# A change to a kernel

A Trainium2 kernel in raw Bass. Each change is traced through the code before it is run; then its result is given, and at the end why.

## The inputs

From the reference program:

~~~python
kernel_name = 'mk_prb_d1_jaxref_r2_8f5806'
_drawn_inputs = setup_inputs
def setup_inputs(seed: int=0):
    np.random.seed(seed)
    _w = jnp.asarray
    def _L0_attn_setup():
        import jax, jax.numpy as jnp
        import numpy as np
        D_MODEL = 512
        N_HEADS = 64
        D_HEAD = D_MODEL // N_HEADS
        B = 2
        S = 1024
        def _xavier(key, fan):
            lim = np.sqrt(6.0 / (2 * fan)).astype(np.float32)
            return jax.random.uniform(key, (fan, fan), dtype=jnp.float32, minval=-lim, maxval=lim)
        key = jax.random.key(seed)
        ks = jax.random.split(key, 9)
        blim = 1.0 / np.sqrt(D_MODEL)
        def bias(k):
            return jax.random.uniform(k, (D_MODEL,), dtype=jnp.float32, minval=-blim, maxval=blim)
        return {'x': jax.random.normal(ks[0], (B, S, D_MODEL), dtype=jnp.float32), 'Wq': _xavier(ks[1], D_MODEL), 'bq': bias(ks[2]), 'Wk': _xavier(ks[3], D_MODEL), 'bk': bias(ks[4]), 'Wv': _xavier(ks[5], D_MODEL), 'bv': bias(ks[6]), 'Wo': _xavier(ks[7], D_MODEL), 'bo': jnp.zeros((D_MODEL,), dtype=jnp.float32), 'beta': jnp.zeros((1,), dtype=jnp.float32)}
    _L0_attn_in = _L0_attn_setup()
    def _L0_ffn_setup():
        import jax, jax.numpy as jnp
        import numpy as np
        FP8_MAX = 448.0
        key = jax.random.key(seed)
        k_x, k_w, k_b = jax.random.split(key, 3)
        B, S, IN, OUT = (4, 4096, 512, 512)
        x = jax.random.normal(k_x, (B, S, IN), dtype=jnp.float32)
        w_fp32 = jax.random.normal(k_w, (OUT, IN), dtype=jnp.float32)
        weight_fp8 = w_fp32.astype(jnp.float8_e4m3fn).astype(jnp.float32)
        bias = jax.random.normal(k_b, (OUT,), dtype=jnp.float32)
        input_scale = jnp.ones((1,), dtype=jnp.float32)
        weight_scale = jnp.ones((1,), dtype=jnp.float32)
        return {'x': x, 'weight_fp8': weight_fp8, 'bias': bias, 'input_scale': input_scale, 'weight_scale': weight_scale}
    _L0_ffn_in = _L0_ffn_setup()
    _d = {'L0_attn_x': _L0_attn_in['x'], 'L0_attn_Wq': _L0_attn_in['Wq'], 'L0_attn_bq': _L0_attn_in['bq'], 'L0_attn_Wk': _L0_attn_in['Wk'], 'L0_attn_bk': _L0_attn_in['bk'], 'L0_attn_Wv': _L0_attn_in['Wv'], 'L0_attn_bv': _L0_attn_in['bv'], 'L0_attn_Wo': _L0_attn_in['Wo'], 'L0_attn_bo': _L0_attn_in['bo'], 'L0_attn_beta': _L0_attn_in['beta'], 'L0_ffn_weight_fp8': _L0_ffn_in['weight_fp8'], 'L0_ffn_bias': _L0_ffn_in['bias'], 'L0_ffn_input_scale': _L0_ffn_in['input_scale'], 'L0_ffn_weight_scale': _L0_ffn_in['weight_scale']}
    _x0 = _d['L0_attn_x']
    _d['L0_attn_x'] = jax.random.normal(jax.random.fold_in(jax.random.key(seed), 1), (4, 2048, 512), dtype=_x0.dtype)
    del _x0
    return _d
def setup_inputs(seed=0):
    import zlib
    import numpy as np
    out = dict(_drawn_inputs(seed))
    spreads = {'L0_attn_bo': (0.0, 0.8)}
    factors = {'L0_attn_Wq': 8.0,
     'L0_attn_bq': 24.819,
     'L0_attn_Wk': 8.0,
     'L0_attn_bk': 27.858,
     'L0_attn_Wv': 8.0,
     'L0_attn_bv': 8.0,
     'L0_attn_Wo': 8.0}
    for name, (base, spread) in spreads.items():
        noise = np.random.default_rng([zlib.crc32(name.encode()), seed]).standard_normal(out[name].shape)
        drawn = base * np.exp(spread * noise) if base else spread * noise
        out[name] = jnp.asarray(drawn.astype(out[name].dtype))
    for name, factor in factors.items():
        out[name] = (out[name] * factor).astype(out[name].dtype)
    return out
~~~

## The kernel

This version passes the check below. Parts that the changes do not touch are left out, as marked.

~~~python
from contextlib import ExitStack
import numpy as np
import concourse.bass as bass
import concourse.mybir as mybir
F32 = mybir.dt.float32
F16 = mybir.dt.float16
I32 = mybir.dt.int32
ALU = mybir.AluOpType
ACT = mybir.ActivationFunctionType
AX = mybir.AxisListType
P = 128
SEQS = 4
TOK = P // SEQS
LEN = 2048
DM = 512
HEADS = 64
DH = DM // HEADS
J = 4
# ... lines 19 to 24 stand in the diff
LOOP_END = 60
SLOTS = 4
VW = DH + 1
GW = SEQS * VW
EPS = 1e-5
# ... lines 30 to 37 left out
MATRICES = 5
MQ, MK, MV, MO, MF = range(MATRICES)
C_ID = 0
C_HEAD = C_ID + P
C_SEQ = C_HEAD + J
C_PAIR = C_SEQ + SEQS
C_TRI = C_PAIR + SP
C_ALL = C_TRI + TOK
class Step:
# ... lines 47 to 56 left out
    def parity(self):
# ... lines 58 to 62 left out
    def half(self):
# ... lines 64 to 67 left out
    def exists(self):
        return not isinstance(self.k, int) or 0 <= self.off < STEPS
    def after(self, n):
        return not isinstance(self.k, int) or self.off >= n
# ... lines 72 to 79 left out
def build(nc, x, wq, bq, wk, bk, wv, bv, wo, bo, beta, wf, bf, in_scale, w_scale, const, out):
    x_t = x.rearrange("b (t s) d -> t b s d", s=TOK)
    out_t = out.rearrange("b (t s) d -> t b s d", s=TOK)
    with ExitStack() as ctx:
        def sb(name, shape, dt=F32):
            return ctx.enter_context(nc.sbuf_tensor(name, shape, dt))
        def ps(name, cols):
            return ctx.enter_context(nc.psum_tensor(name, [P, cols], F32))
        def sem(name):
            return ctx.enter_context(nc.semaphore(name))
        cst = sb("cst", [P, C_ALL])
        ident = cst[:, C_ID:C_ID + P]
        head_mask = cst[:, C_HEAD:C_HEAD + J]
        seq_mask = cst[:, C_SEQ:C_SEQ + SEQS]
        pair_mask = cst[:, C_PAIR:C_PAIR + SP]
        tri = cst[:, C_TRI:C_TRI + TOK]
        w_hi = sb("w_hi", [P, MATRICES, KC, DM], F16)
        w_lo = sb("w_lo", [P, MATRICES, KC, DM], F16)
        w_own = [sb(f"w_own{n}", [P, KC, DM]) for n in range(3)]
        bias = sb("bias", [P, 5, DM])
        scal = sb("scal", [P, 3])
        amax = sb("amax", [P, MATRICES])
        amax_all = sb("amax_all", [P, MATRICES])
# ... lines 103 to 108 left out
        out_up, out_dn = sb("out_up", [P, 1]), sb("out_dn", [P, 1])
# ... lines 110 to 113 left out
        lo_sum, lo_total = sb("lo_sum", [P, 1]), sb("lo_total", [P, 1])
        top, top_row = sb("top", [P, 1]), sb("top_row", [P, P])
# ... lines 116 to 135 left out
        xq = sb("xq", [P, SLOTS, KC, P], F16)
        q_max = sb("q_max", [P, HEADS])
        k_max = sb("k_max", [P, HEADS])
        k_sum = sb("k_sum", [P, HEADS])
        q_shift = sb("q_shift", [P, DM])
        k_shift = sb("k_shift", [P, DM])
        q_e = sb("q_e", [P, DM])
# ... lines 143 to 154 stand in the diff
        st_run = sb("st_run", [P, SEQS // SP, G // J, SP, J, VW])
        st_pairs = sb("st_pairs", [P, 2, G, J, SP, VW])
        den_rec = sb("den_rec", [P, 2, G * SP])
        a_n = sb("a_n", [P, SEQS, G, DH])
        ah = sb("ah", [P, J, P], F16)
        al = sb("al", [P, J, P], F16)
# ... lines 161 to 182 stand in the diff
        amax_turned, top_spread, lo_turned = sem("amax_turned"), sem("top_spread"), sem("lo_turned")
        chain = sem("chain")
        mult_ready, beta_exped, in_inv_ready = sem("mult_ready"), sem("beta_exped"), sem("in_inv_ready")
        wo_ordered, lo_summed, lo_shared = sem("wo_ordered"), sem("lo_summed"), sem("lo_shared")
        wt_done, wh_ready, wl_ready = sem("wt_done"), sem("wh_ready"), sem("wl_ready")
        bias_ready, obias_ready = sem("bias_ready"), sem("obias_ready")
        primed, oseed_ready = sem("primed"), sem("oseed_ready")
        kseed_ready, qseed_ready = sem("kseed_ready"), sem("qseed_ready")
        bvT_done, bvh_ready, bvl_ready = sem("bvT_done"), sem("bvh_ready"), sem("bvl_ready")
        bvo_done, fold_ready = sem("bvo_done"), sem("fold_ready")
        x_loaded = [sem(f"x_loaded{n}") for n in range(SLOTS)]
        r_loaded = [sem("r_loaded0"), sem("r_loaded1")]
        stored = [sem("stored0"), sem("stored1")]
        stats_ready, mv_ready, rstd_ready = sem("stats_ready"), sem("mv_ready"), sem("rstd_ready")
        var_ready, half_ready, guess_ready = sem("var_ready"), sem("half_ready"), sem("guess_ready")
        newton_const = sem("newton_const")
        newton_steps = sem("newton_steps")
        xn_ready, xh_ready, xl_ready = sem("xn_ready"), sem("xh_ready"), sem("xl_ready")
        x_turned, xq_turned = sem("x_turned"), sem("xq_turned")
        y_ready, yexp_ready, magic_ready = sem("y_ready"), sem("yexp_ready"), sem("magic_ready")
        ysum_ready, yround_ready, xq_ready = sem("ysum_ready"), sem("yround_ready"), sem("xq_ready")
        q_done, k_done, v_done = sem("q_done"), sem("k_done"), sem("v_done")
        qmax_ready, qshift_ready, qe_ready = sem("qmax_ready"), sem("qshift_ready"), sem("qe_ready")
        kmax_ready, kshift_ready, ke_ready = sem("kmax_ready"), sem("kshift_ready"), sem("ke_ready")
# ... lines 207 to 213 stand in the diff
        strun_ready, stpairs_ready = sem("strun_ready"), sem("stpairs_ready")
        a_done, rec_ready, an_ready = sem("a_done"), sem("rec_ready"), sem("an_ready")
        aT_done, ah_ready, al_ready = sem("aT_done"), sem("ah_ready"), sem("al_ready")
        dve_waited, pe_waited = sem("dve_waited"), sem("pe_waited")
        f_done, o_done, o_ready = sem("f_done"), sem("o_done"), sem("o_ready")
# ... lines 219 to 230 left out
        def heads(ap):
            return ap.rearrange("p (h d) -> p h d", d=DH)
        def per_head(ap):
            return ap[:, :, None].to_broadcast([P, HEADS, DH])
        def flat(ap):
            return ap.rearrange("p c s -> p (c s)")
        @block.sync
        def _(sp):
            def load_x(t):
                if t.after(SLOTS):
                    sp.wait_ge(xn_ready, (t - SLOTS + 1).n)
                sp.dma_start(x_in[:, t.slot, :], x_t[t.n]).then_inc(x_loaded[t.slot], 16)
            def move_v(t):
                sp.wait_ge(vp_ready, (t + 1).n)
# ... lines 245 to 254 stand in the diff
                if t.after(2):
                    sp.wait_ge(v_done, (t - 1).n)
                sp.dma_start_transpose(xT[:, t.parity].rearrange("p h c s -> p (h c) s"),
                                       x_split[:, :, :].rearrange("p h d -> p (h d)")).then_inc(x_turned, 16)
            def turn_xq(t):
                sp.wait_ge(xq_ready, (t + 1).n)
                if t.after(SLOTS):
                    sp.wait_ge(f_done, (t - SLOTS + 1).n)
                sp.dma_start_transpose(xq[:, t.slot, :, :], xq_rows[:, :]).then_inc(xq_turned, 16)
            def body(i):
# ... lines 265 to 273 left out
                if t.exists():
                    sp.wait_ge(o_ready, (t + 1).n)
                    sp.dma_start(out_t[t.n], o_sb[:, t.parity, :]).then_inc(stored[t.parity], 16)
                if i.exists():
                    sp.dma_start(x_res[:, i.parity, :], x_t[i.n]).then_inc(r_loaded[i.parity], 16)
# ... lines 279 to 283 left out
            sp.dma_start(cst[:, :], const).then_inc(c_loaded, 16)
# ... lines 285 to 290 left out
            sp.wait_ge(v_cleared, 2)
            for i in range(STEPS + 2):
                body(Step(0, i))
            for n in range(2):
                sp.wait_ge(stored[n], 16 * (STEPS // 2))
        @block.gpsimd
        def _(pool):
            gp = nc.gpsimd
            gp.memset(three_halves[:, :], 1.5).then_inc(newton_const, 1)
            pool.wait_ge(newton_const, 1)
            def root(t):
# ... lines 302 to 305 left out
                for n in range(NEWTON):
                    done = t.half * (4 * NEWTON - 1) + 4 * n
                    sq, half, plus, nxt = (newton[:, n, c, :] for c in range(4))
# ... lines 309 to 336 left out
            def pair_values(t):
# ... lines 338 to 340 left out
                for c in range(SP):
                    last = gp.tensor_tensor(v_pairs[:, c].rearrange("p h w -> p (h w)"),
# ... lines 343 to 354 left out
            for n in range(2):
                gp.memset(v_groups[:, n], 0.0).then_inc(v_cleared, 1)
            gp.memset(st_pairs[:, 1].rearrange("p g j c w -> p (g j c w)"), 0.0).then_inc(st_cleared, 1)
# ... lines 358 to 370 left out
            gp.tensor_tensor(bias[:, 3, :], bias[:, 3, :], bias[:, 4, :], ALU.add).then_inc(obias_ready, 1)
            iterations(pool, body)
        @block.scalar
        def _(act):
            sc = nc.scalar
            act.wait_ge(m_loaded, 48)
            sc.activation(exp_beta[:, :], scal[:, 0:1], ACT.Exp).then_inc(beta_exped, 1)
            act.wait_ge(in_inv_ready, 1)
            def high_input(t):
# ... lines 380 to 382 left out
                sc.activation(x_split[:, 0, :], xn[:, :], ACT.Copy).then_inc(xh_ready, 1)
# ... lines 384 to 386 left out
                sc.activation(y[:, :], xn[:, :], ACT.Copy, scale=in_inv[:, :]).then_inc(y_ready, 1)
            def spread_state(t, seqs):
                to = (t + 1).parity
                if seqs[0] == 0:
                    act.wait_ge(strun_ready, (t + 1).n)
                    if t.after(1):
                        act.wait_ge(a_done, t.n)
                    else:
                        act.wait_ge(st_cleared, 1)
                for b in seqs:
                    for u in range(J):
                        last = sc.activation(st_pairs[TOK * b:TOK * (b + 1), to, u::J, :, b % SP, :],
                                             st_run[TOK * u:TOK * (u + 1), b // SP, :, b % SP, :, :],
                                             ACT.Copy)
                if seqs[-1] == SEQS - 1:
# ... lines 402 to 407 stand in the diff
                    act.wait_ge(kshift_ready, (i + 1).n)
                    if i.after(2):
                        act.wait_ge(state_done, (i - 1).n)
                        act.wait_ge(kT_ready, (i - 1).n)
# ... lines 412 to 453 stand in the diff
                        act.wait_ge(scores_done, (i - 1).n * 2)
                    for j in range(J):
                        last = sc.activation(q_heads[:, i.parity, :, j, :], qT[:, i.parity, :, :],
                                             ACT.Copy, scale=head_mask[:, j:j + 1])
                    last.then_inc(qheads_ready, 1)
                if (i - 1).exists() and i.exists():
                    spread_state(i - 1, range(SP))
            def high_parts(m):
                for c in range(KC):
                    n = turn.index(m) * KC + c
                    act.wait_ge(wt_done, n + 1)
                    sc.activation(w_hi[:, m, c, :], bank_of(n), ACT.Copy,
                                  scale=w_mult[:, m:m + 1]).then_inc(wh_ready, 1)
            def late_weights():
                act.wait_ge(w_loaded[MO], 16)
                for oc in range(KC):
                    last = sc.activation(wo_sorted[:, oc, :].rearrange("p (u h r) -> p u h r", u=J, h=2),
                                         w_nat[MO][:, oc, :].rearrange("p (h u r) -> p u h r", u=J, h=2),
                                         ACT.Copy)
                last.then_inc(wo_ordered, 1)
# ... lines 474 to 476 left out
                act.wait_ge(wl_ready, chunks - KC)
                sc.activation(lo_abs, w_lo[:, MF, :, :].rearrange("p c d -> p (c d)"), ACT.Abs,
                              accum_out=lo_sum[:, :]).then_inc(lo_summed, 1)
            high_input(Step(0, 0))
            act.wait_ge(w_loaded[MV], 16)
# ... lines 482 to 490 left out
            sc.activation(k_ps[:, :], bias[:, MK, :], ACT.Copy).then_inc(kseed_ready, 1)
            sc.activation(q_ps[:, :], bias[:, MQ, :], ACT.Copy).then_inc(qseed_ready, 1)
# ... lines 493 to 496 left out
        def _(dve):
            links = [0]
            def link(instruction):
                instruction.then_inc(chain, 1)
                links[0] += 1
                dve.wait_ge(chain, links[0])
# ... lines 503 to 512 left out
            def variances(t):
# ... lines 514 to 521 left out
                dve.wait_ge(half_ready, (t + PAIR).half)
                v.tensor_scalar(guess[:, :].bitcast(I32), shifted[:, :], -1, RSQRT_GUESS,
                                ALU.mult, ALU.add).then_inc(guess_ready, 1)
            def normalise(t):
                dve.wait_ge(rstd_ready, (t + PAIR).half)
# ... lines 527 to 529 left out
                v.tensor_scalar(xn[:, :], x_in[:, t.slot, :], mv[:, t.slot, 0:1],
                                rstd[:, t.slot:t.slot + 1], ALU.subtract, ALU.mult).then_inc(xn_ready, 1)
            def magic(t):
# ... lines 533 to 538 left out
                v.tensor_scalar(y_magic[:, :], y_exp[:, :], FP8_MIN_NORMAL, ROUND_TO_4_BITS,
                                ALU.max, ALU.mult).then_inc(magic_ready, 1)
# ... lines 541 to 546 left out
            def shift(i, bank, done, mx, mx_ready, sh, sh_ready, exped):
                dve.wait_ge(done, (i + 1).n)
                v.tensor_reduce(mx[:, :], heads(bank[:, :]), AX.X, ALU.max).then_inc(mx_ready, 1)
# ... lines 550 to 554 left out
            def mask_state(t):
                dve.wait_ge(state_done, (t + 1).n)
                for n in range(SEQS // SP):
                    last = v.tensor_tensor(
                        st_masked[:, n].rearrange("p q c j w -> p (q c) j w"),
                        a_state[:, n, :].rearrange("p (g j w) -> p g j w", j=J, w=VW),
                        head_mask[:, None, :, None].to_broadcast([P, G // 2, J, VW]), ALU.mult)
                last.then_inc(masked_ready, 1)
            def add_state(t):
                dve.wait_ge(masked_ready, (t + 1).n)
                if t.after(1):
                    dve.wait_ge(stpairs_ready, t.n)
                v.tensor_tensor(st_run[:, :, :, :, :, :], st_run[:, :, :, :, :, :], st_masked[:, :, :, :, :, :],
# ... lines 568 to 577 stand in the diff
                for n in range(2):
                    a_n_ps = a_view[:, n, :].rearrange("p (m w) -> p m w", w=VW)
                    last = v.reciprocal(den_rec[:, n, :], a_n_ps[:, :, DH])
                last.then_inc(rec_ready, 1)
                dve.wait_ge(rec_ready, (t + 1).n)
                if t.after(1):
                    dve.wait_ge(aT_done, t.n)
                for n in range(SEQS // SP):
                    a_n_ps = a_view[:, n, :].rearrange("p (m c w) -> p m c w", c=SP, w=VW)
                    rec = den_rec[:, n, :].rearrange("p (m c) -> p m c", c=SP)
                    last = v.tensor_tensor(
                        a_n[:, SP * n:SP * (n + 1), :, :].rearrange("p c m d -> p m c d"),
                        a_n_ps[:, :, :, 0:DH],
                        rec[:, :, :, None].to_broadcast([P, G, SP, DH]), ALU.mult)
                last.then_inc(an_ready, 1)
            def key_sums(i):
                dve.wait_ge(ke_ready, (i + 1).n)
                v.tensor_reduce(k_sum[:, :], heads(k_e[:, i.parity, :]), AX.X, ALU.add)\
                    .then_inc(ksum_ready, 1)
                dve.wait_ge(ksum_ready, (i + 1).n)
# ... lines 598 to 610 stand in the diff
                dve.wait_ge(r_loaded[t.parity], (t + 2).half * 16)
                if t.after(2):
                    dve.wait_ge(stored[t.parity], t.half * 16)
                v.scalar_tensor_tensor(o_sb[:, t.parity, :], k_ps[:, :], out_dn[:, :],
                                       x_res[:, t.parity, :], ALU.mult, ALU.add).then_inc(o_ready, 1)
# ... lines 616 to 627 stand in the diff
                if i.after(2):
                    dve.wait_ge(qheads_ready, (i - 1).n)
                    dve.wait_ge(a_done, (i - 1).n)
                v.transpose(qT[:, i.parity].rearrange("p g s -> p (g s)"), q_e[:, :]).then_inc(qT_ready, 1)
            def body(i, last_weights=None, fold=False):
# ... lines 633 to 638 left out
                    normalise(i + 1)
                if i.exists():
                    shift(i, k_ps, k_done, k_max, kmax_ready, k_shift, kshift_ready, ke_ready)
                if t.exists():
                    mask_scores(t, 0)
# ... lines 644 to 658 stand in the diff
                if i.exists():
                    key_sums(i)
                if i.exists():
                    shift(i, q_ps, q_done, q_max, qmax_ready, q_shift, qshift_ready, qe_ready)
                if t.exists():
                    mask_scores(t, 2)
                    mask_scores(t, 3)
# ... lines 666 to 672 stand in the diff
                if i.exists():
                    turn_queries(i)
                if t.exists() and i.exists():
                    add_state(t)
                if (i + 1).exists():
                    quantise(i + 1)
                if i.exists():
                    scale_values(i)
            def largest(m):
                dve.wait_ge(w_loaded[m], 16)
                v.tensor_reduce(amax[:, m:m + 1], w_nat[m][:, :, :], AX.XY, ALU.max,
# ... lines 684 to 694 stand in the diff
                                     None, ALU.bitwise_and))
                link(v.tensor_scalar(w_scale_dn[:, part], w_top[:, part], 2.0, None, ALU.mult))
                link(v.reciprocal(w_scale_up[:, part], w_scale_dn[:, part]))
            def low_parts(m):
                for c in range(KC):
                    n = turn.index(m) * KC + c
# ... lines 701 to 717 left out
            link(v.tensor_scalar(neg_scales[:, :], both_scales[:, :], -1.0, None, ALU.mult))
            link(v.tensor_tensor(abs_scales[:, :], both_scales[:, :], neg_scales[:, :], ALU.max))
            largest(MK)
            normalise(Step(0, 0))
            largest(MQ)
            magic(Step(0, 0))
            largest(MV)
# ... lines 725 to 731 stand in the diff
            low_parts(MK)
            low_parts(MQ)
            low_parts(MV)
            largest(MF)
# ... lines 736 to 742 stand in the diff
            link(v.tensor_tensor(out_up[:, :], up_product[:, :], w_scale_up[:, MF:], ALU.min))
            link(v.tensor_tensor(w_mult[:, MO:MF], out_up[:, :], w_scale_dn[:, MV:MO], ALU.mult))
            v.tensor_tensor(w_mult[:, MF:], both_scales[:, :], out_up[:, :], ALU.mult).then_inc(mult_ready, 1)
            link(v.reciprocal(out_dn[:, :], out_up[:, :]))
            dve.wait_ge(beta_exped, 1)
            link(v.tensor_tensor(q_exp_scale[:, :], exp_beta[:, :], w_scale_dn[:, MQ:MQ + 1], ALU.mult))
# ... lines 749 to 752 left out
            body(Step(0, 1), fold=True)
            iterations(dve, body, first=2)
        @block.tensor
        def _(pe):
            mm = nc.tensor.matmul
# ... lines 758 to 763 stand in the diff
                       stop=False, skip_group_check=seeded)
                    mm(bank[:, :], xT[:, t.parity, 0, c, :], w_lo[:, m, c, :], start=False, stop=False,
                       skip_group_check=seeded)
                    last = mm(bank[:, :], xT[:, t.parity, 1, c, :], w_hi[:, m, c, :], start=False,
                              stop=(c == KC - 1), skip_group_check=seeded)
                return last
            def project_out(bank, rest):
                for j in range(J):
                    mm(bank[:, :], ah[:, j, :], w_hi[:, MO, j, :], start=(j == 0 and not rest), stop=False,
                       skip_group_check=rest)
                    mm(bank[:, :], ah[:, j, :], w_lo[:, MO, j, :], start=False, stop=False,
                       skip_group_check=rest)
                    last = mm(bank[:, :], al[:, j, :], w_hi[:, MO, j, :], start=False, stop=(j == J - 1),
                              skip_group_check=rest)
# ... lines 778 to 797 stand in the diff
                pe.wait_ge(ke_ready, (t + 1).n)
                pe.wait_ge(vpairs_ready, (t + 1).n)
                if t.after(1):
                    pe.wait_ge(an_ready, t.n)
                pe.sem_inc(pe_waited, 1)
                for c4 in range(G // J):
                    for u in range(J):
                        g = J * c4 + u
                        for n in range(SEQS // SP):
                            rows = slice(SP * TOK * n, SP * TOK * (n + 1))
                            col = DM * n + SP * J * VW * c4
                            last = mm(a_ps[TOK * u:TOK * (u + 1), col:col + SP * J * VW],
# ... lines 810 to 812 left out
                last.then_inc(state_done, 1)
            def keys(i):
                pe.wait_ge(x_turned, (i + 1).n * 16)
                pe.wait_ge(kseed_ready, (i + 1).n)
                project(k_ps, i, MK, seeded=True).then_inc(k_done, 1)
            def queries(i):
                pe.wait_ge(qseed_ready, (i + 1).n)
                project(q_ps, i, MQ, seeded=True).then_inc(q_done, 1)
# ... lines 821 to 838 stand in the diff
                pe.wait_ge(oseed_ready, (t + 1).n)
                for c in range(KC):
                    last = mm(k_ps[:, :], xq[:, t.slot, c, :], w_hi[:, MF, c, :], start=False,
                              stop=False, skip_group_check=True)
                    if low_part:
                        last = mm(k_ps[:, :], xq[:, t.slot, c, :], w_lo[:, MF, c, :], start=False,
                                  stop=False, skip_group_check=True)
                last.then_inc(f_done, 1)
            def output_product(t):
                pe.wait_ge(ah_ready, (t + 1).n)
                pe.wait_ge(al_ready, (t + 1).n)
                project_out(k_ps, rest=True).then_inc(o_done, 1)
            def inter(t, more):
# ... lines 852 to 858 left out
                pe.sem_inc(pe_waited, 1)
                for h in range(2):
                    for gp in range(GP):
                        for u in range(J):
                            g = G // 2 * h + GP * u + gp
                            for n in range(SEQS // SP):
                                rows = slice(SP * TOK * n, SP * TOK * (n + 1))
                                mm(a_rows[TOK * u:TOK * (u + 1), n, h, gp].rearrange("p j r -> p (j r)"),
# ... lines 867 to 887 stand in the diff
                    keys(i)
                if t.exists():
                    scores(t, 0)
                    if i.exists():
                        state(t)
                if d.exists():
# ... lines 894 to 903 stand in the diff
                if last_weights:
                    last_weights()
                if t.exists():
                    scores(t, 1)
                if fold:
                    pe.wait_ge(vp_ready, 1)
# ... lines 910 to 916 stand in the diff
                if t.exists():
                    inter(t, i.exists())
# ... lines 919 to 926 stand in the diff
                else:
                    pe.wait_ge(w_loaded[m], 16)
                for c in range(KC):
                    n = turn.index(m) * KC + c
                    if last_in_bank(n) == 0:
                        turn_top(slice(0, MO), MO, 1)
                    if last_in_bank(n) is not None:
                        pe.wait_ge(wl_ready, last_in_bank(n) + 1)
                    for oc in range(KC):
                        src = (wo_sorted if m == MO else w_nat[m])[:, oc, c * P:(c + 1) * P]
                        dst = bank_of(n)[:, oc * P:(oc + 1) * P]
                        if m == MV:
                            dst = bank_of(n).rearrange("p (g q u f) -> p q u g f", g=GP, q=KC, f=J * DH)[:, oc]
                        last = transpose(dst, src, ident)
                    last.then_inc(wt_done, 1)
# ... lines 942 to 956 stand in the diff
            pe.wait_ge(wl_ready, qkv_chunks)
            mm(k_ps[:, :], w_hi[:, MK, 0, 0:P], w_hi[:, MK, 0, :], start=True, stop=True)
            mm(q_ps[:, :], w_hi[:, MK, 0, 0:P], w_hi[:, MK, 0, :], start=True, stop=True).then_inc(primed, 1)
            body(Step(0, 0), last_weights=late_weights)
            body(Step(0, 1), fold=True)
            pe.wait_ge(lo_shared, 1)
# ... lines 963 to 991 left out
~~~

## The check

Each version is built for the chip and then run in the instruction-level simulator with its race detector on. The run must end, and the outputs must be finite and agree with the reference within bounds. A version can fail by a data race, a semaphore race, a deadlock, NaN or inf, wrong values, a read of memory that it has not written, or a refusal by the build. The simulator fills memory that was never written with NaN and refuses most reads of bytes that still belong to an earlier tile. The race detector takes semaphore waits and drains, with what follows from them, as order. Queue order serves between TensorE's matmuls and transposes, except in the row-tile case below; on another engine it does not order a compute instruction's write after an earlier compute instruction's read, whatever the distance. It also counts as data races, when nothing orders them, two engines on one PSUM bank and 32-partition quadrant, reads included; two matmuls from different row tiles of one tiling mode into one bank and quadrant; and two Pool instructions in which different Q7 cores both read or both write the same 16 partitions, the cores being counted from each operand's start partition. A wait on an engine's compute instruction covers its earlier compute instructions. Most reads of SBUF or PSUM bytes last written under another tensor's name are refused, padding included.

## Change 1, to the kernel above

~~~diff
--- before.py
+++ after.py
@@ -19,6 +19,7 @@
 GP = 2
 SP = 2
 G = HEADS // J
+CL = G // J
 KC = DM // P
 STEPS = LEN // TOK
 PEELED = 4
@@ -143,12 +144,10 @@
         k_e = sb("k_e", [P, 2, DM])
         vp = sb("vp", [P, 2, HEADS, VW])
         qT = sb("qT", [P, 2, G, TOK])
-        kT = sb("kT", [P, G, TOK])
-        k_pairs = w_own[1][:, :, :].rearrange("p (n c) (g s) -> p n (c g) s", n=2, s=TOK)\
-            .rearrange("p n (g c) s -> p n g c s", c=SP)
+        kT = sb("kT", [P, 2, G, TOK])
         q_heads = sb("q_heads", [P, 2, G, J, TOK])
-        v_groups = sb("v_groups", [P, 2, GP * SP, SEQS // SP, G // GP, J, VW])
-        att = sb("att", [P, SEQS // SP, G // GP, J, TOK])
+        v_groups = sb("v_groups", [P, 2, CL, SEQS, J * J, VW])
+        att = sb("att", [P, SEQS, J, J, TOK])
         v_pairs = w_own[0][:, :, :].rearrange("p c d -> p (c d)")[:, 0:SP * HEADS * VW]\
             .rearrange("p (c h w) -> p c h w", c=SP, h=HEADS)
         st_masked = sb("st_masked", [P, SEQS // SP, G // J, SP, J, VW])
@@ -161,22 +160,22 @@
         o_sb = sb("o_sb", [P, 2, DM])
         w_nat = [None] * MATRICES
         w_nat[MK], w_nat[MQ], w_nat[MV] = (w[:, :, :] for w in w_own)
-        w_nat[MF] = att[:, :, :, :, :].rearrange("p b g j s -> p (b g j s)").rearrange("p (c d) -> p c d", c=KC)
+        w_nat[MF] = att[:, :, :, :, :].rearrange("p b u j s -> p (b u j s)").rearrange("p (c d) -> p c d", c=KC)
         w_nat[MO] = q_heads[:, 1].rearrange("p g j s -> p (g j s)").rearrange("p (c d) -> p c d", c=KC)
         wo_sorted = w_nat[MK]
         bv_sorted = o_sb[:, 0, :]
         q_ps = ps("q_ps", DM)
         k_ps = ps("k_ps", DM)
-        vo_ps = ps("vo_ps", DM)
-        t_ps = ps("t_ps", DM)
-        s_ps = ps("s_ps", 2 * DM)
+        s_ps = ps("s_ps", SEQS * DM)
+        s_banks = s_ps[:, :].rearrange("p (b u w) -> p b u w", b=SEQS, u=J)
+        top_ps = s_ps[:, (SEQS - 1) * DM:SEQS * DM]
         a_ps = ps("a_ps", 2 * DM)
         a_halves = a_ps[:, :].rearrange("p (n w) -> p n w", n=2)
         a_state = a_halves[:, :, 0:G // 2 * J * VW]
         a_view = a_halves[:, :, 0:G * SP * VW]
         a_rows = a_view.rearrange("p n (h l j r) -> p n h l j r", h=2, l=GP, j=J)
         setup_banks = [b[:, n * DM:(n + 1) * DM] for b, n in
-                       ((q_ps, 0), (k_ps, 0), (vo_ps, 0), (s_ps, 0), (s_ps, 1), (a_ps, 0), (a_ps, 1))]
+                       ((q_ps, 0), (k_ps, 0), (s_ps, 2), (s_ps, 0), (s_ps, 1), (a_ps, 0), (a_ps, 1))]
         c_loaded, b_loaded, m_loaded = sem("c_loaded"), sem("b_loaded"), sem("m_loaded")
         w_loaded = [sem(f"w_loaded{n}") for n in range(MATRICES)]
         amax_ready, amax_shared = sem("amax_ready"), sem("amax_shared")
@@ -207,7 +206,7 @@
         ksum_ready, krec_ready, vp_ready = sem("ksum_ready"), sem("krec_ready"), sem("vp_ready")
         qT_ready, kT_ready = sem("qT_ready"), sem("kT_ready")
         qheads_ready, v_cleared, st_cleared = sem("qheads_ready"), sem("v_cleared"), sem("st_cleared")
-        kpairs_ready, vpairs_ready = sem("kpairs_ready"), sem("vpairs_ready")
+        vpairs_ready = sem("vpairs_ready")
         v_moved = [[sem(f"v_moved{n}_{b}") for b in range(SEQS)] for n in range(2)]
         scores_done, att_ready = sem("scores_done"), sem("att_ready")
         state_done, masked_ready = sem("state_done"), sem("masked_ready")
@@ -245,10 +244,9 @@
                 if t.after(2):
                     sp.wait_ge(a_done, (t - 1).n)
                 for b in range(SEQS):
-                    for gp in range(GP):
-                        to = SP * gp + b % SP
-                        sp.dma_start(v_groups[TOK * to:TOK * (to + 1), t.parity, to, b // SP],
-                                     vp[TOK * b:TOK * (b + 1), t.parity, HEADS // GP * gp:HEADS // GP * (gp + 1)])\
+                    for c in range(CL):
+                        sp.dma_start(v_groups[TOK * c:TOK * (c + 1), t.parity, c, b],
+                                     vp[TOK * b:TOK * (b + 1), t.parity, J * J * c:J * J * (c + 1)])\
                             .then_inc(v_moved[t.parity][b], 16)
             def turn_x(t):
                 sp.wait_ge(xl_ready, (t + 1).n)
@@ -402,6 +400,9 @@
                     last.then_inc(stpairs_ready, 1)
             def body(i, last_weights=None, fold=False):
                 d = i - 2
+                if i.exists() and i.after(1):
+                    act.wait_ge(vp_ready, i.n)
+                    sc.activation(q_ps[:, :], bias[:, MQ, :], ACT.Copy).then_inc(qseed_ready, 1)
                 if (i + 1).exists():
                     high_input(i + 1)
                 if i.exists():
@@ -412,42 +413,33 @@
                     sc.activation(k_e[:, i.parity, :], k_shift[:, :], ACT.Exp, scale=k_exp_scale[:, :])\
                         .then_inc(ke_ready, 1)
                 if d.exists():
-                    if not i.exists():
-                        act.wait_ge(o_ready, d.n)
+                    act.wait_ge(aT_done, (d + 1).n)
+                    if d.after(1):
+                        act.wait_ge(o_done, d.n)
+                    sc.activation(flat(ah[:, :, :]), k_ps[:, :], ACT.Copy).then_inc(ah_ready, 1)
                     if d.off == 0 and isinstance(d.k, int):
                         act.wait_ge(fold_ready, 1)
+                    act.wait_ge(al_ready, (d + 1).n)
                     sc.activation(k_ps[:, :], bias[:, 3, :], ACT.Copy, scale=out_up[:, :])\
                         .then_inc(oseed_ready, 1)
-                t = i - 2
-                if t.exists():
-                    act.wait_ge(aT_done, (t + 1).n)
-                    if t.after(1):
-                        act.wait_ge(o_done, t.n)
-                    sc.activation(flat(ah[:, :, :]), t_ps[:, :], ACT.Copy).then_inc(ah_ready, 1)
                 if fold:
                     act.wait_ge(bvT_done, 1)
-                    sc.activation(flat(ah[:, :, :]), t_ps[:, :], ACT.Copy).then_inc(bvh_ready, 1)
+                    sc.activation(flat(ah[:, :, :]), k_ps[:, :], ACT.Copy).then_inc(bvh_ready, 1)
                 if last_weights:
                     last_weights()
                 if d.exists() and (i - 1).exists():
                     spread_state(d, range(SP, SEQS))
                 if i.exists():
-                    act.wait_ge(kT_ready, (i + 1).n)
-                    if i.after(2):
-                        act.wait_ge(scores_done, (i - 1).n * 2)
-                    for c in range(SP):
-                        last = sc.activation(k_pairs[:, i.parity, :, c, :], kT[:, :, :], ACT.Copy,
-                                             scale=pair_mask[:, c:c + 1])
-                    last.then_inc(kpairs_ready, 1)
                     act.wait_ge(qshift_ready, (i + 1).n)
                     if i.after(1):
                         act.wait_ge(qT_ready, i.n)
                     sc.activation(q_e[:, :], q_shift[:, :], ACT.Exp, scale=q_exp_scale[:, :])\
                         .then_inc(qe_ready, 1)
                     if (i + 1).exists():
-                        sc.activation(q_ps[:, :], bias[:, MQ, :], ACT.Copy).then_inc(qseed_ready, 1)
                         if d.exists():
                             act.wait_ge(o_ready, (d + 1).n)
+                        elif fold:
+                            act.wait_ge(bvl_ready, 1)
                         sc.activation(k_ps[:, :], bias[:, MK, :], ACT.Copy).then_inc(kseed_ready, 1)
                     act.wait_ge(qT_ready, (i + 1).n)
                     if i.after(2):
@@ -568,10 +560,10 @@
                                 ALU.add).then_inc(strun_ready, 1)
             def mask_scores(t, c):
                 dve.wait_ge(scores_done, t.n * 2 + c // 2 + 1)
-                v.tensor_tensor(att[:, c % 2, 4 * (c // 2):4 * (c // 2) + 4, :, :]
-                                .rearrange("p g j s -> p (g j) s"),
-                                s_ps[:, DM * (c % 2):DM * (c % 2 + 1)].rearrange("p (h s) -> p h s", s=TOK),
-                                tri[:, None, :].to_broadcast([P, 4 * J, TOK]), ALU.mult)\
+                seqs, half = slice(c % 2 * SP, c % 2 * SP + SP), slice(c // 2 * 2, c // 2 * 2 + 2)
+                v.tensor_tensor(att[:, seqs, half, :, :].rearrange("p b u j s -> p b (u j) s"),
+                                s_banks[:, seqs, half, :].rearrange("p b u (j s) -> p b (u j) s", s=TOK),
+                                tri[:, None, None, :].to_broadcast([P, SP, 2 * J, TOK]), ALU.mult)\
                     .then_inc(att_ready, 1)
             def normalise_attention(t):
                 dve.wait_ge(a_done, (t + 1).n)
@@ -598,13 +590,13 @@
                 if i.after(2):
                     dve.wait_ge(state_done, (i - 1).n)
                     for b in range(SEQS):
-                        dve.wait_ge(v_moved[i.parity][b], i.half * 16 * GP)
+                        dve.wait_ge(v_moved[i.parity][b], i.half * 16 * CL)
                 v.reciprocal(vp[:, i.parity, :, DH].rearrange("p (l q j) -> p q l j", l=GP, j=J),
                              k_sum[:, :].rearrange("p (q l j) -> p q l j", l=GP, j=J))\
                     .then_inc(krec_ready, 1)
-                if i.after(1):
-                    dve.wait_ge(kpairs_ready, i.n)
-                v.transpose(kT[:, :, :].rearrange("p g s -> p (g s)"), k_e[:, i.parity, :])\
+                if i.after(2):
+                    dve.wait_ge(scores_done, (i - 1).n * 2)
+                v.transpose(kT[:, i.parity].rearrange("p g s -> p (g s)"), k_e[:, i.parity, :])\
                     .then_inc(kT_ready, 1)
             def output(t):
                 dve.wait_ge(o_done, (t + 1).n)
@@ -616,12 +608,12 @@
             def scale_values(i):
                 dve.wait_ge(v_done, (i + 1).n)
                 dve.wait_ge(krec_ready, (i + 1).n)
-                v.tensor_tensor(vp[:, i.parity, :, 0:DH], heads(vo_ps[:, :]),
+                v.tensor_tensor(vp[:, i.parity, :, 0:DH], heads(q_ps[:, :]),
                                 vp[:, i.parity, :, DH:VW].to_broadcast([P, HEADS, DH]), ALU.mult)\
                     .then_inc(vp_ready, 1)
             def split_low(t):
                 dve.wait_ge(ah_ready, (t + 1).n)
-                v.tensor_tensor(flat(al[:, :, :]), t_ps[:, :], flat(ah[:, :, :]), ALU.subtract)\
+                v.tensor_tensor(flat(al[:, :, :]), k_ps[:, :], flat(ah[:, :, :]), ALU.subtract)\
                     .then_inc(al_ready, 1)
             def turn_queries(i):
                 dve.wait_ge(qe_ready, (i + 1).n)
@@ -644,15 +636,15 @@
                     mask_scores(t, 1)
                 if t.exists() and i.exists():
                     mask_state(t)
+                if d.exists():
+                    split_low(d)
                 if i.parity == 0 and (i + PAIR).exists():
                     variances(i + PAIR)
                 if (i + 1).exists():
                     magic(i + 1)
-                if d.exists():
-                    split_low(d)
                 if fold:
                     dve.wait_ge(bvh_ready, 1)
-                    v.tensor_tensor(flat(al[:, :, :]), t_ps[:, :], flat(ah[:, :, :]), ALU.subtract)\
+                    v.tensor_tensor(flat(al[:, :, :]), k_ps[:, :], flat(ah[:, :, :]), ALU.subtract)\
                         .then_inc(bvl_ready, 1)
                 if last_weights:
                     last_weights()
@@ -666,7 +658,7 @@
                 if fold:
                     dve.wait_ge(bvo_done, 1)
                     dve.wait_ge(obias_ready, 1)
-                    v.scalar_tensor_tensor(bias[:, 3, :], vo_ps[:, :], out_dn[:, :], bias[:, 3, :],
+                    v.scalar_tensor_tensor(bias[:, 3, :], q_ps[:, :], out_dn[:, :], bias[:, 3, :],
                                            ALU.mult, ALU.add).then_inc(fold_ready, 1)
                 if d.exists():
                     output(d)
@@ -684,11 +676,11 @@
                                 apply_absolute_value=True).then_inc(amax_ready, 1)
             def spread_top(n, done):
                 dve.wait_ge(amax_turned, done)
-                link(v.tensor_reduce(top[0:n, :], t_ps[0:n, 0:P], AX.X, ALU.max))
+                link(v.tensor_reduce(top[0:n, :], top_ps[0:n, 0:P], AX.X, ALU.max))
                 v.tensor_copy(top_row[0:n, :], top[0:n, 0:1].to_broadcast([n, P])).then_inc(top_spread, 1)
             def largest_low():
                 dve.wait_ge(lo_turned, 1)
-                v.tensor_reduce(lo_total[0:1, :], t_ps[0:1, 0:P], AX.X, ALU.max).then_inc(lo_shared, 1)
+                v.tensor_reduce(lo_total[0:1, :], top_ps[0:1, 0:P], AX.X, ALU.max).then_inc(lo_shared, 1)
             def powers(part):
                 link(v.tensor_scalar(amax_all[:, part], amax_all[:, part], 1e-18, 1e18, ALU.max, ALU.min))
                 link(v.tensor_scalar(w_top[:, part].bitcast(I32), amax_all[:, part].bitcast(I32), EXPONENT,
@@ -725,7 +717,7 @@
             quantise(Step(0, 0))
             spread_top(MO, 1)
             dve.wait_ge(amax_shared, 1)
-            link(v.tensor_copy(amax_all[:, 0:MO], t_ps[:, P:P + MO]))
+            link(v.tensor_copy(amax_all[:, 0:MO], top_ps[:, P:P + MO]))
             powers(slice(0, MO))
             v.tensor_copy(w_mult[:, 0:MO], w_scale_up[:, 0:MO]).then_inc(mult_ready, 1)
             dve.wait_ge(mult_ready, 1)
@@ -736,7 +728,7 @@
             largest(MO)
             spread_top(MATRICES - MO, 2)
             dve.wait_ge(amax_shared, 2)
-            link(v.tensor_copy(amax_all[:, MO:], t_ps[:, P:P + MATRICES - MO]))
+            link(v.tensor_copy(amax_all[:, MO:], top_ps[:, P:P + MATRICES - MO]))
             link(v.tensor_tensor(amax_all[:, MF:], amax_all[:, MF:], abs_scales[:, :], ALU.mult))
             powers(slice(MO, MATRICES))
             link(v.tensor_tensor(up_product[:, :], w_scale_up[:, MO:MF], w_scale_up[:, MV:MO], ALU.mult))
@@ -758,6 +750,8 @@
             transpose = nc.tensor.transpose
             def v_head(g):
                 return J * (G // GP * (g % GP) + g // GP)
+            def class_group(c, u):
+                return G // 2 * (c % 2) + GP * u + c // 2
             def project(bank, t, m, seeded):
                 for c in range(KC):
                     mm(bank[:, :], xT[:, t.parity, 0, c, :], w_hi[:, m, c, :], start=(c == 0 and not seeded),
@@ -778,20 +772,20 @@
                 return last
             def scores(t, half):
                 if half == 0:
-                    pe.wait_ge(kpairs_ready, (t + 1).n)
+                    pe.wait_ge(kT_ready, (t + 1).n)
                     pe.wait_ge(qheads_ready, (t + 1).n)
                     if t.after(1):
-                        pe.wait_ge(att_ready, t.n * 4)
-                else:
-                    pe.wait_ge(att_ready, t.n * 4 + 2)
+                        pe.wait_ge(att_ready, (t - 1).n * 4 + 2)
+                elif t.after(1):
+                    pe.wait_ge(att_ready, t.n * 4)
                 pe.sem_inc(pe_waited, 1)
-                for q in range(4):
-                    for gp in range(GP):
-                        g = GP * (4 * half + q) + gp
-                        for n in range(SEQS // SP):
-                            rows = slice(SP * TOK * n, SP * TOK * (n + 1))
-                            last = mm(s_ps[SP * TOK * gp:SP * TOK * (gp + 1), DM * n + P * q:DM * n + P * (q + 1)],
-                                      k_pairs[rows, t.parity, g, :, :].rearrange("p c s -> p (c s)"),
+                for u in range(2 * half, 2 * half + 2):
+                    for turn_ in range(CL):
+                        for b in range(SEQS):
+                            c = (b + turn_) % CL
+                            g = class_group(c, u)
+                            rows = slice(TOK * b, TOK * (b + 1))
+                            last = mm(s_banks[TOK * c:TOK * (c + 1), b, u, :], kT[rows, t.parity, g, :],
                                       q_heads[rows, t.parity, g, :, :], start=True, stop=True)
                 last.then_inc(scores_done, 1)
             def state(t):
@@ -821,18 +815,18 @@
             def values(i, fold):
                 if fold:
                     pe.wait_ge(fold_ready, 1)
-                if i.after(1):
-                    pe.wait_ge(vp_ready, i.n)
-                project(vo_ps, i, MV, seeded=False).then_inc(v_done, 1)
+                pe.wait_ge(qshift_ready, (i + 1).n)
+                project(q_ps, i, MV, seeded=False).then_inc(v_done, 1)
             def turn_attention(t):
                 pe.wait_ge(an_ready, (t + 1).n)
-                if t.after(1):
-                    pe.wait_ge(al_ready, t.n)
+                if (t + 2).exists():
+                    pe.wait_ge(kshift_ready, (t + 3).n)
                 else:
-                    pe.wait_ge(bvl_ready, 1)
+                    pe.wait_ge(o_ready, t.n)
                 for b in range(SEQS):
-                    last = transpose(t_ps[:, :].rearrange("p (j b s) -> p b j s", b=SEQS, s=TOK)[:, b],
-                                     a_n[:, b, :, :].rearrange("p g d -> p (g d)"), ident)
+                    last = mm(k_ps[:, :].rearrange("p (j b s) -> p b j s", b=SEQS, s=TOK)[:, b],
+                              a_n[:, b, :, :].rearrange("p g d -> p (g d)"), ident, start=(b == 0),
+                              stop=(b == SEQS - 1), is_transpose=True, skip_group_check=True)
                 last.then_inc(aT_done, 1)
             def quantised(t, low_part):
                 pe.wait_ge(xq_turned, (t + 1).n * 16)
@@ -867,21 +861,20 @@
                                    qT[rows, t.parity, g, :],
                                    st_pairs[rows, t.parity, g].rearrange("p j c w -> p (j c w)"),
                                    start=(h == 0 and gp == 0), stop=False, skip_group_check=True)
-            def intra(t, h):
-                pe.wait_ge(att_ready, t.n * 4 + 2 * h + 2)
-                if h == 0:
-                    for b in range(SEQS):
-                        pe.wait_ge(v_moved[t.parity][b], (t + 2).half * 16 * GP)
-                    pe.sem_inc(pe_waited, 1)
-                for n in range(SEQS // SP):
+            def intra(t):
+                pe.wait_ge(att_ready, (t + 1).n * 4)
+                for b in range(SEQS):
+                    pe.wait_ge(v_moved[t.parity][b], (t + 2).half * 16 * CL)
+                pe.sem_inc(pe_waited, 1)
+                for b in range(SEQS):
+                    cols = slice(VW * (b % SP), VW * (b % SP + 1))
                     for j in range(J):
                         for u in range(J):
-                            last = mm(a_rows[TOK * u:TOK * (u + 1), n, h, :, j, :],
-                                      att[:, n, J * h + u, j, :],
-                                      v_groups[:, t.parity, :, n, J * h + u, j, :], start=False, stop=True,
-                                      skip_group_check=True)
-                if h == 1:
-                    last.then_inc(a_done, 1)
+                            last = mm(a_rows[TOK * u:TOK * (u + 1), b // SP, :, :, j, cols]
+                                      .rearrange("p h l w -> p l h w"),
+                                      att[:, b, u, j, :], v_groups[:, t.parity, :, b, J * u + j, :],
+                                      start=False, stop=True, skip_group_check=True)
+                last.then_inc(a_done, 1)
             def body(i, low_part=True, last_weights=None, fold=False):
                 t, d = i - 1, i - 2
                 if i.exists():
@@ -894,10 +887,10 @@
                     turn_attention(d)
                 if fold:
                     pe.wait_ge(bias_ready, 3)
+                    pe.wait_ge(kshift_ready, (i + 1).n)
                     for j in range(J):
-                        last = transpose(t_ps[:, P * j:P * (j + 1)],
-                                         bv_sorted[:, P * j:P * (j + 1)],
-                                         ident)
+                        last = mm(k_ps[:, P * j:P * (j + 1)], bv_sorted[:, P * j:P * (j + 1)], ident,
+                                  start=(j == 0), stop=(j == J - 1), is_transpose=True, skip_group_check=True)
                     last.then_inc(bvT_done, 1)
                 if i.exists():
                     queries(i)
@@ -910,7 +903,8 @@
                     pe.wait_ge(wl_ready, chunks)
                     pe.wait_ge(bvh_ready, 1)
                     pe.wait_ge(bvl_ready, 1)
-                    project_out(vo_ps, rest=False).then_inc(bvo_done, 1)
+                    pe.wait_ge(qshift_ready, (i + 1).n)
+                    project_out(q_ps, rest=False).then_inc(bvo_done, 1)
                 if d.exists():
                     quantised(d, low_part)
                     output_product(d)
@@ -919,8 +913,7 @@
                 if i.exists():
                     values(i, fold)
                 if t.exists():
-                    intra(t, 0)
-                    intra(t, 1)
+                    intra(t)
             def transpose_weights(m):
                 if m == MO:
                     pe.wait_ge(wo_ordered, 1)
@@ -942,15 +935,15 @@
             def turn_top(part, ready, done):
                 n = part.stop - part.start
                 pe.wait_ge(amax_ready, ready)
-                transpose(t_ps[0:n, 0:P], amax[:, part], ident).then_inc(amax_turned, 1)
+                transpose(top_ps[0:n, 0:P], amax[:, part], ident).then_inc(amax_turned, 1)
                 pe.wait_ge(top_spread, done)
-                transpose(t_ps[:, P:P + n], top_row[0:n, :], ident[0:n, 0:n]).then_inc(amax_shared, 1)
+                transpose(top_ps[:, P:P + n], top_row[0:n, :], ident[0:n, 0:n]).then_inc(amax_shared, 1)
             def late_weights():
                 turn_top(slice(MO, MATRICES), MATRICES, 2)
                 transpose_weights(MF)
                 transpose_weights(MO)
                 pe.wait_ge(lo_summed, 1)
-                transpose(t_ps[0:1, 0:P], lo_sum[:, :], ident).then_inc(lo_turned, 1)
+                transpose(top_ps[0:1, 0:P], lo_sum[:, :], ident).then_inc(lo_turned, 1)
             pe.wait_ge(c_loaded, 16)
             for m in (MK, MQ, MV):
                 transpose_weights(m)
~~~

### Trace

1. Hunks in order.
- New `CL = G // J` = 4.
- `kT` gets a parity axis, `k_pairs` goes, and `v_groups` and `att` are reshaped.
- PSUM: `vo_ps` and `t_ps` go. `s_ps` becomes 4 banks, viewed by `s_banks` as (seq b, u, 128), and `top_ps` is its bank 3. `setup_banks` takes s_ps bank 2.
- `kpairs_ready` is removed.
- `move_v` loops over 4 classes, so `v_moved` rises by 64 per sequence and step.
- ACT: the q seed moves to the top of the body behind `vp_ready`. The ah copy and the out seed use `k_ps`. The k_pairs copies and their waits are removed.
- DVE: `mask_scores` takes two banks and two u values. `kT` waits on `scores_done`. Values read `q_ps`, `split_low` reads `k_ps` and moves up, and the fold reads `q_ps`. The tops move to `top_ps`.
- PE: `scores` is re-tiled and its waits change. `values`, `turn_attention`, `intra`, the fold and `turn_top` are rewired.

2. Space. PSUM before: 1+1+1+1+2+2 = 8 banks; after: 1+1+4+2 = 8. `v_groups`: 2·4·2·8·4·9 = 4608 words before, 2·4·4·16·9 = 4608 after. `att` stays at 2048 words. `kT` grows by 16·32·4 = 2 KiB per partition. The total is not printed; the growth is small.

3. Does the head numbering in `intra` agree with `inter`? `class_group(c,u)` = 8(c%2)+2u+c//2. With h=c%2 and l=c//2, `inter` writes g = 8h+2u+l into `a_rows[..., h, gp=l]`. The intra output is rearranged to (l, h, w), so column block 2l+h = c. `v_head(g)` = 4(8l+4h+u) = 16c+4u, and `v_groups` holds heads 16c to 16c+15, indexed `J * u + j`. Example: c=3, u=2 gives g=8+4+1=13, v_head=4(8+6)=56=48+8. It agrees. Output 2·2·9 = 36 columns, moving 4·9 = 36.

4. Is `v_groups` zero off the diagonal? `gp.memset(v_groups[:, n], 0.0)` clears both parities, and `move_v` writes only block (c, c). Its four DMAs per b give 64, matching `(t + 2).half * 16 * CL` and `i.half * 16 * CL`.

5. Row tiles in `scores`: `rows = slice(TOK * b, ...)` writes only bank b, so no two row tiles share a bank. K=32, M=32, N=4·32=128, inside one bank at u·128. Closed by `s_banks[TOK * c:TOK * (c + 1), b, u, :]`.

6. The waits in `scores`. Formerly half 1 waited `att_ready, t.n * 4 + 2`, which covered both half-0 masks of the same t. Now half 0 waits `(t - 1).n * 4 + 2` and half 1 `t.n * 4`, and neither waits at t=0. The columns of the two halves differ: u 0,1 against u 2,3. The banks do not, since `for b in range(SEQS)` writes all four banks in each half. `mask_scores(t, 0)` reads `s_banks[:, 0:2, 0:2, :]`, banks 0 and 1, all partitions, after `scores_done` reaches `t.n * 2 + 1`. Can it overlap `scores(t, 1)`? Disjoint columns do not help: the Trainium skill's PSUM page says that two engines on one bank and quadrant collide even at disjoint columns.

7. Does something else order them? Trip i=1, t=0, in PE order:
- `keys(1)`, then `scores(0,0)`, which brings scores_done to 1;
- `state(0)`, waiting `ke_ready` 1 and `vpairs_ready` 1;
- the fold, waiting `bias_ready` 3 and `kshift_ready` 2;
- `queries(1)`, waiting `qseed_ready` 2;
- `scores(0,1)`, with no att wait.

DVE order: the shift that gives `kshift_ready` 2, then `mask_scores(0,0)`, then `mask_scores(0,1)`. So `kshift_ready` comes before the masks. `qseed_ready` 2 comes from ACT after `vp_ready` 1, which ends DVE body 0, earlier still. No PE wait before `scores(0,1)` needs mask 0 or 1, and neither mask waits for `scores_done` 2. The pair is unordered: PE writes banks 0 and 1, all quadrants, while DVE reads them.

8. A middle trip, t=5, i=6, d=4. `scores(5,0)` waits att_ready 18, which is masks 0 and 1 of t=4. Masks 2 and 3 of t=4 are DVE work before the `add_state`, `quantise` and `scale_values` of body 5. `keys(6)` waits `kseed_ready` 7, given by ACT in body 5 after `o_ready`, whose `output` follows those masks. Half 0 may thus be covered by that chain. `scores(5,1)` waits att_ready 20, all of t=4. In between, `state(5)` waits `an_ready` 5, `turn_attention(4)` waits `kshift_ready` 7 and `queries(6)` waits `vp_ready` 6 through ACT. All precede `mask_scores(5,0)` on DVE. The same pair is open again. At the last trip, t=63, i=64, `turn_attention(62)` waits `o_ready` 62, from body 63, so it is open there too.

9. The remaining places. `k_ps`: keys, the DVE shift, `turn_attention` behind `kshift_ready`, the ah copy behind `aT_done`, al behind `ah_ready`, the seed behind `al_ready`, then products and `output`; the next seed waits `o_ready`, or `bvl_ready` in the fold. `q_ps`: the shift, then values behind `qshift_ready`; the seed is behind `vp_ready`. In the fold, `fold_ready` guards values. These chains are ordered.

10. Deadlock? ACT waits `al_ready` (d+1); DVE reaches `split_low(d)` after masks 0 and 1 and `mask_state`, which need only `scores(t,0)` and `state(t)`. PE issues those before `turn_attention(d)`. `queries(i)` needs only the previous body's `vp_ready`. No cycle is found.

11. Operands: the mask input is PSUM [128,2,8,32] with one PSUM tensor, and `tri` and `att` are in SBUF. The `is_transpose=True` matmuls take fp32 to fp32 PSUM; the printed lines show no refusal.

12. Weighing: the first fault expected is the bank conflict between `scores(t, 1)` and `mask_scores(t, 0)` or `(t, 1)`, open on every trip from t=0, whatever the columns. No earlier build fault or hang was traced. The forecast is a data race.

Verdict before the run: it fails with a data race (chance of passing: 4 in 100).

### Result

The version failed with a data race.

~~~text
PsumBankConflict: PSUM bank conflict (core 0): PE WRITE(s_ps) and the earlier DVE READ(s_ps) both use PSUM bank 2, partitions 0-31, and nothing orders them: the earlier instruction is DVE instruction #95 and engine PE is only synchronized with DVE instructions through #94.
Prior Instruction I-3140 : DVE TensorTensor wait:S[scores_done]>=1 out=[dt.float32@att_set:[[2048, 128], [512, 2], [1, 256]]] in=[dt.float32@s_ps_set:[[2048, 128], [512, 2], [1, 256]], dt.float32@cst_set+138:[[170, 128], [0, 2], [0, 8], [1, 32]]] op=AluOpType.mult  update:S[att_ready]++1
Current Instruction I-4288 :  PE Matmult out=[dt.float32@s_ps_set+256:[[2048, 32], [1, 128]]] in=[dt.float32@q_heads_set+512:[[4096, 32], [1, 128]], dt.float32@kT_set+128:[[1024, 32], [1, 32]]] start_tensor_calc=True stop_tensor_calc=True tile_size=(32, 32) tile_position=(0, 0) 
~~~

## Trying a fix

Steps 6 and 7 found it: I-4288, writing at `s_ps_set+256` (b=0, u=2), is `scores(0, 1)`; I-3140, DVE #95, is `mask_scores(0, 0)`. PE, synchronized through #94, needs both half-0 masks counted, at t=0 too. Half 0 is already covered by `intra(t - 1)`.

~~~diff
--- before.py
+++ after.py
@@ -777,6 +777,6 @@
                     if t.after(1):
                         pe.wait_ge(att_ready, (t - 1).n * 4 + 2)
-                elif t.after(1):
-                    pe.wait_ge(att_ready, t.n * 4)
+                else:
+                    pe.wait_ge(att_ready, t.n * 4 + 2)
                 pe.sem_inc(pe_waited, 1)
                 for u in range(2 * half, 2 * half + 2):
~~~

Four masks per step make `t.n * 4 + 2` the count after masks 0 and 1 of t, so half 1 writes no bank still being read. Those masks need only `scores(t, 0)`, and masks 2 and 3 follow `scores_done` of half 1, so neither a cycle nor an early count appears. The next half 0 follows `intra`, which waits for all four. A second fault in the rewired `k_ps` or `q_ps` chains could still show, but they traced as ordered. Chance of passing: 86 in 100.

The patched version passed the check.

The pass confirms the cause, and the patch cures the fault; the patched version was not run on a chip. It gives up the overlap of `scores(t, 1)` with masks 0 and 1 of the same t and keeps the rest of the change. The forecast's "need only `scores(t, 0)`" holds for the masks' own wait: on DVE they also follow `shift(i, k_ps, ...)`, which waits `k_done`. The half-0 wait stays, made redundant by `intra`.

## Why change 1 failed

The rule is printed in the check: two engines on one PSUM bank and quadrant need an order, reads included. Before the change, half 1's `pe.wait_ge(att_ready, t.n * 4 + 2)` gave it. The Trainium skill's PSUM page says that the hardware does not arbitrate such a pair and that colliding readers mostly get wrong data, so a chip would be harmed whenever the two overlap (not run).

The trace in hindsight. Steps 6 and 7 decided it, and their counts recompute.

Step 10's "`queries(i)` needs only the previous body's `vp_ready`" is false as worded: its seed also follows, in ACT's order, `spread_state(i - 2, ...)`, which waits `strun_ready` and, from its second step, `a_done`. Its "need only `scores(t, 0)` and `state(t)`" likewise leaves out `shift(i, k_ps, ...)`, which stands before the masks on DVE while `i` exists.

Step 8's "may thus be covered" was left open, though the wait in `intra(t - 1)` closes it. Its "All precede" rests, for `an_ready`, on a call to `normalise_attention` that is not printed. Step 9 skipped the `top_ps` reads in bank 3 of `s_ps`. Its "the next seed waits `o_ready`, or `bvl_ready` in the fold" does not hold for body 0, where neither wait is made and ACT's earlier wait on `kshift_ready` stands before the seed.

The patched version's pass settles, in the simulator, the doubts of steps 9 to 11: the `k_ps` and `q_ps` chains, deadlock and the operands.

To carry over. When a change gives two phases different PSUM columns and loosens the wait between them, check each phase's accesses against the other engines' reads and writes by bank and 32-partition quadrant. Different columns of one bank do not separate two engines.
